# A change to a kernel

A Trainium2 kernel in raw Bass. Each change is traced through the code before it is run; then its result is given, and at the end why.

## The inputs

From the reference program:

~~~python
kernel_name = 'mk_recurrent_d2_jaxref_r8_2ba5a2'
~~~

The reference program's inputs, by name, type and shape:

~~~text
L0_attn_x: float32 [2, 1024, 128]
L0_attn_Wq: float32 [128, 128]
L0_attn_bq: float32 [128]
L0_attn_Wk: float32 [128, 128]
L0_attn_bk: float32 [128]
L0_attn_Wv: float32 [128, 128]
L0_attn_bv: float32 [128]
L0_attn_Wp: float32 [128, 128]
L0_attn_bp: float32 [128]
L0_attn_bias_table: float32 [249, 16]
L0_attn_temperature: float32 [1]
L0_ffn_router_w: float32 [8, 128]
L0_ffn_expert_bias: float32 [8]
L0_ffn_w1: float32 [8, 256, 128]
L0_ffn_w3: float32 [8, 256, 128]
L0_ffn_w2: float32 [8, 128, 256]
L0_ffn_sw1: float32 [2, 256, 128]
L0_ffn_sw3: float32 [2, 256, 128]
L0_ffn_sw2: float32 [2, 128, 256]
L1_attn_W_Q: float32 [128, 128]
L1_attn_W_K: float32 [128, 128]
L1_attn_W_V: float32 [128, 128]
L1_attn_W_O: float32 [128, 128]
L1_ffn_ln1_w: float32 [128]
L1_ffn_ln1_b: float32 [128]
L1_ffn_ln2_w: float32 [128]
L1_ffn_ln2_b: float32 [128]
L1_ffn_smha_sim: float32 [128, 8]
L1_ffn_smha_gates: float32 [8]
L1_ffn_q_proj: float32 [8, 128, 128]
L1_ffn_k_proj: float32 [8, 128, 128]
L1_ffn_v_proj: float32 [8, 128, 128]
L1_ffn_o_proj: float32 [8, 128, 128]
L1_ffn_moe_sim: float32 [128, 8]
L1_ffn_moe_gates: float32 [8]
L1_ffn_w1: float32 [8, 128, 128]
L1_ffn_w2: float32 [8, 128, 128]
~~~

## The kernel

This version passes the check below. Parts that the changes do not touch are left out, as marked.

~~~python
import math
from contextlib import ExitStack
import concourse.bass as bass
from concourse import mybir
F32 = mybir.dt.float32
BF16 = mybir.dt.bfloat16
ALU = mybir.AluOpType
ACT = mybir.ActivationFunctionType
AX = mybir.AxisListType
P = 128
C = 128
BATCH, SEQ = 2, 1024
TOK = BATCH * SEQ
NT = TOK // P
NC = TOK // 512
HEADS, HD = 16, 8
HG = 4
NG = HEADS // HG
GROUPS = BATCH * NG
KT = SEQ // P
PARTS = 3
STACK = PARTS * PARTS * HD
HID = 256
EXP = 8
FFN_SEQ = EXP + 2
REL = 249
DREV = 384
NEG = -1.0e30
LN_EPS = 1e-5
class Chain:
    def __init__(self, eng, sem):
        self.eng, self.sem, self.n, self.term = eng, sem, 0, 0
    def link(self, ins):
        self.n += 1
        ins.then_inc(self.sem, 1)
        self.eng.wait_ge(self.sem, self.term + self.n)
    def enter(self, it, per):
        self.start, self.per, self.term = self.n, per, it * per
    def leave(self, iters):
        assert self.n - self.start == self.per, (self.n - self.start, self.per)
        self.n, self.term = self.start + self.per * iters, 0
def t_steps(layer):
    if layer == 0:
        return [(h, k, 0) for h in range(2) for k in range(KT)]
    return [(h, k, max(0, k - 4 * h) * P) for h in range(2) for k in range(4 * h + 4)]
def s_units(layer):
    order = list(range(2, KT)) + [0, 1]
    return [(j, q, SEQ if layer == 0 else (q + 1) * P) for q in order for j in range(HG)]
def ring_plan(layer, carry, s_phase, t_phase):
    steps = t_steps(layer)
    n = len(steps)
    plan = [[] for _ in range(n)]
    first_of_half1 = next(i for i, s in enumerate(steps) if s[0] == 1)
    if carry:
        plan[1].append(("R", 1))
    if t_phase:
        plan[first_of_half1 + 1].append(("R", 0))
    if s_phase:
        units = s_units(layer)
        span = n - 2 if t_phase else n
        total, done, at = sum(u[2] for u in units), 0, 0
        for u in units:
            while at < span - 1 and done >= total * (at + 1) / span:
                at += 1
            plan[at].append(("S", u))
            done += u[2]
        plan[span - 1].append(("M",))
    return plan
def block_net(nc, a, out):
    ctx = ExitStack()
    with ctx:
        def sb(name, shape, dt=F32):
            return ctx.enter_context(nc.sbuf_tensor(name, shape, dt))
        def sem(name):
            return ctx.enter_context(nc.semaphore(name))
        def dram(name, shape, dt):
            return nc.dram_tensor(name, shape, dt).ap()
# ... lines 78 to 81 left out
        PS = ctx.enter_context(nc.psum_tensor("PS", [P, 8 * 512], F32))
        def bank(n, lo=0, hi=512):
            return PS[:, n * 512 + lo:n * 512 + hi]
        xT = sb("xT", [P, TOK])
# ... lines 86 to 89 left out
        sel = sb("sel", [P, P])
# ... lines 91 to 99 left out
        router = sb("router", [P, 3, EXP])
        simsq = sb("simsq", [P, 2, EXP])
        cols = sb("cols", [P, 10])
        bvb = sb("bvb", [P, C])
        erow = sb("erow", [P, 3, EXP])
        small = sb("small", [P, 10, NT])
        gl = sb("gl", [P, 3, 160])
        combT = sb("combT", [P, P])
        mx = sb("mx", [P, HG * KT])
        mres = sb("mres", [HG * KT, P])
        mrow = sb("mrow", [HG * KT, PARTS, P], BF16)
        fw = sb("fw", [P, 6 * 1024])
        arena = sb("arena", [P, 144 * 256])
        def at(kib, size):
            return arena[:, kib * 256:(kib + size) * 256]
        def bf(kib, size):
            return at(kib, size).bitcast(BF16)
        stack = {n: bf(k, 16).rearrange("p (s j t) -> p s j t", s=2, j=HG)
                 for n, k in (("Sq", 0), ("Sk", 16), ("Tq", 32), ("Tk", 48))}
        V = at(64, 8).rearrange("p (g k c) -> p g k c", g=GROUPS, k=KT)
# ... lines 120 to 122 left out
        Osb = at(96, 4).rearrange("p (s q) -> p s q", s=2)
        OT = at(100, 32).rearrange("p (g q) -> p g q", g=GROUPS)
# ... lines 125 to 153 left out
        PT = at(128, 16).rearrange("p (k q) -> p k q", k=KT)
# ... lines 155 to 172 left out
        qk_stored = [sem(f"qk_stored{l}") for l in range(2)]
        drev_ready, drev_stored = sem("drev_ready"), sem("drev_stored")
        lg_ps, gx_ready, ge_ready, comb_ready, cb_ps, cb_ev = (sem(n) for n in (
            "lg_ps", "gx_ready", "ge_ready", "comb_ready", "cb_ps", "cb_ev"))
        comb_stored = sem("comb_stored")
        sq_ready, gate_exp, gneg = sem("sq_ready"), sem("gate_exp"), sem("gneg")
        f_w = [sem(f"f_w{s}") for s in range(2)]
        f_c = [sem(f"f_c{s}") for s in range(2)]
        h_ps, a_made, g_made, y_done, y_ev = (sem(n) for n in ("h_ps", "a_made", "g_made", "y_done", "y_ev"))
        att = [{n: sem(f"{n}{l}") for n in (
            "ones_set", "s_ld0", "s_ld1", "t_ld0", "t_ld1", "h_ld0", "h_ld1", "m_ld",
            "ring_full", "ring_free", "st_ps", "e_done", "av_done", "o_ev", "m_ready", "ot_done", "v_staged", "pj_ps", "pj_ev")}
            for l in range(2)]
        rw_in, rw2_in = sem("rw_in"), sem("rw2_in")
        x_made, x_used, x_ev, vt_ps, vt_ev = (sem(n) for n in ("x_made", "x_used", "x_ev", "vt_ps", "vt_ev"))
        s1_ps, s1_max, s1_exp, s1_p, pt_ps, pt_ev, o1_ps, o1_ev = (sem(n) for n in (
            "s1_ps", "s1_max", "s1_exp", "s1_p", "pt_ps", "pt_ev", "o1_ps", "o1_ev"))
        ox_made, ox_used, hs_ev = sem("ox_made"), sem("ox_used"), sem("hs_ev")
        i_ps, i_gelu, i_g, i_used, moe_ps, moe_ev = (sem(n) for n in ("i_ps", "i_gelu", "i_g", "i_used", "moe_ps", "moe_ev"))
        fin_silu, fin_x, fin_ps, fin_ev, stored = (sem(n) for n in ("fin_silu", "fin_x", "fin_ps", "fin_ev", "stored"))
        W_LOADS = 28
        NS = [len(t_steps(l)) for l in range(2)]
        UNITS = len(s_units(0)) + 1
        def ring_base(G):
            return UNITS if isinstance(G, int) and G == 0 else (G - 1) * (UNITS + 2) + (2 * UNITS + 1)
        def ring_after_s(G):
            return UNITS if isinstance(G, int) and G == 0 else (G - 1) * (UNITS + 2) + (2 * UNITS + 1)
        def groups(eng, body, chain=None, per=0):
            body(0, 0, False, True)
            with eng.Fori(0, 3) as it:
                if chain:
                    chain.enter(it, per)
                body(it * 2 + 1, 1, True, True)
                body(it * 2 + 2, 0, True, True)
            if chain:
                chain.leave(3)
            body(GROUPS - 1, 1, True, False)
        block = ctx.enter_context(nc.Block())
        @block.sync
        def _(sp):
# ... lines 213 to 217 left out
            for l in range(2):
                for dst, src in ((wq, ("L0_attn_Wq", "L1_WQT")), (wk, ("L0_attn_Wk", "L1_WKT")), (wv, ("L0_attn_Wv", "L1_WVT"))):
                    sp.dma_start(dst[:, l, :], a[src[l]]).then_inc(w_in, 16)
                    n += 1
                w_v = a[("L0_attn_Wp", "L1_WOT")[l]].rearrange("(g j d) c -> j d g c", g=NG, j=HG)
                for j in range(HG):
                    sp.dma_start(wo[32 * j:32 * j + HD, l, :, :], w_v[j]).then_inc(w_in, 16)
                    n += 1
            for k, name in enumerate(("router_T", "L1_ffn_smha_sim", "L1_ffn_moe_sim")):
# ... lines 227 to 242 left out
            def store_qk(l):
                for which, sp32, dr, order in ((0, qsp, q_dram[l], (0, 1, 2, 0, 1)), (1, ksp, k_dram[l], (0, 1, 2))):
                    sp.wait_ge(split_done, 2 * l + which + 1)
                    for n_, part in enumerate(order):
                        for b in range(BATCH):
                            dst = dr[b * NG:(b + 1) * NG, :, n_, :, :].rearrange("g j d t -> (g j) d t")
                            sp.dma_start(dst, sp32[:, part, b * SEQ:(b + 1) * SEQ]).then_inc(qk_stored[l], 16)
            def load_stack(l, which, G, parity):
                ld = att[l][f"{which.lower()}_ld{parity}"]
                for j in range(HG):
                    for name, dr, np_, step in (("q", q_dram[l], PARTS + 2, 1), ("k", k_dram[l], PARTS, 0)):
                        src = bass.AP(tensor=dr.tensor, offset=G * (HG * np_ * HD * SEQ) + j * np_ * HD * SEQ,
                                      ap=[[step * HD * SEQ, PARTS], [SEQ, PARTS * HD], [1, SEQ]])
                        sp.dma_start(stack[which + name][0:STACK, parity, j, :], src).then_inc(ld, 16)
            def load_bias(G, parity):
                for j in range(HG):
                    src = bass.AP(tensor=drev_dram.tensor, offset=G * (HG * PARTS * DREV) + j * PARTS * DREV,
                                  ap=[[1, P], [DREV, PARTS], [1, 256]])
                    sp.dma_start(Hst[:, parity, j, :, :], src).then_inc(att[0][f"h_ld{parity}"], 16)
            def load_max(l, G, parity):
                A = att[l]
                sp.wait_ge(A["m_ready"], G + 1)
                for part in range(PARTS):
                    dst = stack["Tq"][STACK + part:STACK + part + 1, parity, :, :].rearrange("p j (q t) -> p (j q) t", t=P)
                    sp.dma_start(dst, mrow[:, part, :]).then_inc(A["m_ld"], 16)
            def attention_loads(l):
                A = att[l]
                sp.wait_ge(A["ones_set"], 1)
                sp.wait_ge(qk_stored[l], 16 * 16)
                if l == 0:
                    sp.wait_ge(drev_stored, 16 * PARTS * BATCH)
                load_stack(l, "S", 0, 0)
                if l == 0:
                    load_bias(0, 0)
                load_stack(l, "T", 0, 0)
                load_stack(l, "S", 1, 1)
                if l == 0:
                    load_bias(1, 1)
                load_stack(l, "T", 1, 1)
            def attention_feed(l):
                A = att[l]
                NSJ = NS[l] * HG
                def feed(G, parity, first, s_next, t_next):
                    load_max(l, G, parity)
                    if not first and t_next:
                        sp.wait_ge(A["st_ps"], G * NSJ)
                        if l == 0:
                            load_bias(G + 1, 1 - parity)
                    if s_next:
                        sp.wait_ge(A["ring_full"], ring_after_s(G))
                        load_stack(l, "S", G + 2, parity)
                    if not first and t_next:
                        load_stack(l, "T", G + 1, 1 - parity)
                feed(0, 0, True, True, False)
                with sp.Fori(0, 2) as it:
                    feed(it * 2 + 1, 1, False, True, True)
                    feed(it * 2 + 2, 0, False, True, True)
                feed(5, 1, False, True, True)
                feed(6, 0, False, False, True)
                feed(7, 1, False, False, False)
            store_qk(0)
            sp.wait_ge(drev_ready, 1)
            for part in range(PARTS):
                for b in range(BATCH):
                    dst = drev_dram[b * NG:(b + 1) * NG, :, part, :].rearrange("g j n -> (g j) n")
                    sp.dma_start(dst, dpart[:, part, :]).then_inc(drev_stored, 16)
            sp.wait_ge(cb_ev, 1)
            sp.dma_start(comb_dram[0], combT[:, :]).then_inc(comb_stored, 16)
            sp.wait_ge(comb_stored, 16)
            sp.wait_ge(qk_stored[0], 16 * 16)
            comb_rows = comb_dram[0].rearrange("(e t) k -> e (t k)", e=EXP)
            def load_gate(e, slot):
                sp.dma_start(cwb[:, slot, :], comb_rows[e].partition_broadcast(P)).then_inc(f_c[slot], 16)
            load_gate(0, 1)
            def next_expert(n, slot, routed):
                sp.wait_ge(y_done, n * 8 + 8)
                sp.dma_start(fw0[:, slot, 0:768], a["ffn_w"][n + 2]).then_inc(f_w[slot], 16)
                if routed:
                    load_gate(n + 1, slot)
# ... lines 322 to 327 left out
            attention_feed(0)
            sp.wait_ge(y_ev, NC)
            for n_, name in enumerate(("q_proj", "k_proj", "v_proj", "o_proj", "w1", "w2")):
                sp.dma_start(fw[:, n_ * 1024:(n_ + 1) * 1024].rearrange("p (e c) -> p e c", e=EXP),
# ... lines 332 to 337 left out
            sp.wait_ge(comb_stored, 32)
            sp.wait_ge(att[1]["pj_ev"], NC)
            rows = comb_dram[1].rearrange("(e t) k -> e (t k)", e=EXP)
            for e in range(EXP):
# ... lines 342 to 349 left out
            for c in range(NC):
                sp.wait_ge(fin_ev, c + 1)
                sp.dma_start(o_v[:, 4 * c:4 * c + 4, :], otok[:, 4 * c:4 * c + 4, :]).then_inc(stored, 16)
            sp.wait_ge(stored, 16 * NC)
        @block.gpsimd
        def _(pool):
# ... lines 356 to 375 left out
            def attention(l):
                A = att[l]
                if l == 0:
                    pool.wait_ge(split_done, 2)
                    pool.wait_ge(cb_ev, 1)
                else:
                    pool.wait_ge(cb_ev, 2)
                pool.wait_ge(v_ev, 4 * (l + 1))
                own.link(g.memset(Vst[:, :, :, :, :], 0.0))
                own.link(g.memset(Vst[:, :, :, :, HD:HD + 1], 1.0))
                g.memset(stack["Tk"][64:96, :, :, :], 1.0).then_inc(A["ones_set"], 1)
                pool.wait_ge(A["ones_set"], 1)
                def stage(G, parity, carry, s_phase):
                    if carry:
                        pool.wait_ge(A["av_done"], (G - 1) * NS[l])
                    src = V[:, G, :, :].rearrange("p k (j c) -> p k j c", j=HG)
                    g.tensor_copy(Vst[:, parity, :, :, 0:HD], src).then_inc(A["v_staged"], 1)
                groups(pool, stage)
            attention(0)
            attention(1)
        @block.scalar
        def _(act):
            s = nc.scalar
            def copies(first, dst, count_from):
                for c in range(NC):
                    act.wait_ge(tr_ps, count_from + c + 1)
                    s.activation(dst(c), bank(first + c), ACT.Copy).then_inc(tr_ev, 1)
            def split_hi(l):
                for n, (src, dst) in enumerate(((q32, qsp), (k32, ksp))):
                    act.wait_ge(q_ev if n == 0 else k_ev, 4 * (l + 1))
                    s.activation(dst[:, 0, :], src, ACT.Copy).then_inc(hi_done, 1)
                for n, (src, dst) in enumerate(((q32, qsp), (k32, ksp))):
                    act.wait_ge(rest_done, 2 * l + n + 1)
                    s.activation(dst[:, 1, :], src, ACT.Copy).then_inc(mid_done, 1)
            def gate_exps(n):
                act.wait_ge(gx_ready, n)
                s.activation(gated[:, :, :], gated[:, :, :], ACT.Exp).then_inc(ge_ready, 1)
            def attention(l):
                A = att[l]
                steps = t_steps(l)
                n_exp = len(steps) * HG
                def evac(G, half):
                    if half == 0:
                        act.wait_ge(A["av_done"], G * len(steps) + sum(1 for x in steps if x[0] == 0))
                    else:
                        act.wait_ge(A["av_done"], (G + 1) * len(steps))
                    s.activation(Osb[:, half, :], bank(7), ACT.Copy).then_inc(A["o_ev"], 1)
                def body(G, parity, carry, s_phase):
                    first_of_half1 = next(i for i, x in enumerate(steps) if x[0] == 1)
                    for i, (h, kt, off) in enumerate(steps):
                        for j in range(HG):
                            m = HG * i + j
                            act.wait_ge(A["st_ps"], G * n_exp + m + 1)
                            if i >= 2:
                                act.wait_ge(A["av_done"], G * len(steps) + i - 1)
                            elif carry:
                                act.wait_ge(A["av_done"], G * len(steps) + i - 1)
                            w = 512 - off
                            s.activation(Pr[:, m % 8, 0:w], bank(4 + m % 3, 0, w), ACT.Exp).then_inc(A["e_done"], 1)
                        if i == 0 and carry:
                            act.wait_ge(A["ring_free"], ring_base(G))
                            evac(G - 1, 1)
                        if i == first_of_half1:
                            if carry:
                                act.wait_ge(A["ring_free"], ring_base(G))
                            evac(G, 0)
                groups(act, body)
                act.wait_ge(A["ring_free"], ring_base(GROUPS - 1) + 2)
                evac(GROUPS - 1, 1)
            def root_var(n):
                act.wait_ge(var_ready, n)
                s.activation(small[:, 2, :], small[:, 1, :], ACT.Sqrt).then_inc(rstd_ready, 1)
            def root_squares(n):
                act.wait_ge(ss_ready, n)
                s.activation(gl[:, n, 128:152], gl[:, n, 128:152], ACT.Sqrt).then_inc(norm_ready, 1)
# ... lines 451 to 460 left out
            s.activation(gl[:, 0, 0:2 * EXP], erow[:, 1:3, :].rearrange("p a e -> p (a e)"), ACT.Exp, scale=-1.0).then_inc(gate_exp, 1)
            def silu_units(n_term, base):
                for u in range(8):
                    act.wait_ge(h_ps, n_term + base + u + 1)
                    if not (isinstance(n_term, int) and base + u < 2):
                        act.wait_ge(g_made, n_term + base + u - 1)
                    s.activation(fa[:, u % 2, :], bank(2 * (u % 2)), ACT.Silu).then_inc(a_made, 1)
            silu_units(0, 0)
# ... lines 469 to 473 left out
            for c in range(NC):
                s.activation(n1T[:, 512 * c:512 * (c + 1)], bank(4 + c), ACT.Silu).then_inc(y_ev, 1)
            attention(0)
            copies(4, lambda c: xtok[:, 4 * c:4 * c + 4, :].rearrange("p t c -> p (t c)"), 8)
# ... lines 478 to 492 left out
            for c in range(NC):
                act.wait_ge(att[1]["pj_ps"], c + 1)
                if c == 0:
                    act.wait_ge(att[1]["v_staged"], GROUPS)
                s.activation(sT1[:, 512 * c:512 * (c + 1)], bank(c), ACT.Copy).then_inc(att[1]["pj_ev"], 1)
            with act.Fori(0, BATCH) as b:
                act.wait_ge(x_used, b * EXP + EXP)
# ... lines 500 to 534 left out
        def _(dve):
            own = Chain(dve, dve_own)
            v = nc.vector
            mean, var, rs, dd = small[:, 0, :], small[:, 1, :], small[:, 2, :], small[:, 3, :]
            def layer_norm(n, src, dst, ready=None):
                for t in range(NT):
                    if ready and t % 4 == 0:
# ... lines 542 to 557 left out
            def split_rest(l):
                for n, (src, dst) in enumerate(((q32, qsp), (k32, ksp))):
                    dve.wait_ge(hi_done, 2 * l + n + 1)
                    v.tensor_tensor(src, src, dst[:, 0, :], ALU.subtract).then_inc(rest_done, 1)
                for n, (src, dst) in enumerate(((q32, qsp), (k32, ksp))):
                    dve.wait_ge(mid_done, 2 * l + n + 1)
                    v.tensor_tensor(dst[:, 2, :], src, dst[:, 1, :], ALU.subtract).then_inc(split_done, 1)
            def per_token(x):
                return x.unsqueeze(2).to_broadcast([P, NT, EXP])
            def per_expert(x):
                return x.unsqueeze(1).to_broadcast([P, NT, EXP])
            def gate(n):
# ... lines 570 to 593 left out
                v.tensor_tensor(comb[:, :, :].rearrange("p e t -> p t e"), gated[:, :, :], per_token(small[:, 9, :]),
                                ALU.mult).then_inc(comb_ready, 1)
                dve.wait_ge(cb_ps, n + 1)
                v.tensor_copy(combT[:, :], bank((1, 5, 5)[n], 0, P)).then_inc(cb_ev, 1)
            def gate_logits(n):
                dve.wait_ge(lg_ps, n + 1)
                v.tensor_copy(gl[:, n, 0:152], bank(4, 0, 152)).then_inc(ss_ready, 1)
                dve.wait_ge(norm_ready, n)
                own.link(v.tensor_scalar(gl[:, n, 128:152], gl[:, n, 128:152], 1e-12, None, ALU.max))
                own.link(v.reciprocal(gl[:, n, 128:152], gl[:, n, 128:152]))
                raw = gl[:, n, 0:128].rearrange("p (t e) -> p t e", e=EXP)
                own.link(v.tensor_tensor(lg[:, :, :], raw, per_token(gl[:, n, 128:144]), ALU.mult))
                own.link(v.tensor_tensor(lg[:, :, :], lg[:, :, :], per_expert(gl[:, n, 144:152]), ALU.mult))
                own.link(v.tensor_tensor(lg[:, :, :], lg[:, :, :], per_expert(erow[:, n, :]), ALU.subtract))
            def attention(l):
                A = att[l]
                def unit(U, parity, what):
                    dve.wait_ge(A["ring_full"], U + 1)
                    lo = 1024 * parity
                    if what[0] == "S":
                        j, q, w = what[1]
                        v.reduce_max(mx[:, j * KT + q:j * KT + q + 1], PS[:, lo:lo + w], axis=AX.X).then_inc(A["ring_free"], 1)
                    elif what[0] == "R":
                        G, half = what[1]
                        dst = OT[:, G, 512 * half:512 * (half + 1)]
                        v.reciprocal(dst, PS[:, lo:lo + 512]).then_inc(A["ring_free"], 1)
                        dve.wait_ge(A["ring_free"], U + 1)
                        v.tensor_tensor(dst, dst, Osb[:, half, :], ALU.mult).then_inc(A["ot_done"], 1)
                    else:
                        G = what[1]
                        n = HG * KT
                        src = PS[0:n, lo:lo + P]
                        if not (isinstance(G, int) and G == 0):
                            dve.wait_ge(A["m_ld"], G * 48)
                        own.link(v.tensor_scalar(mrow[:, 0, :], src, -1.0, None, ALU.mult))
                        v.scalar_tensor_tensor(mres[:, :], src, -1.0, mrow[:, 0, :], ALU.mult, ALU.subtract).then_inc(A["ring_free"], 1)
                        dve.wait_ge(A["ring_free"], U + 1)
                        own.link(v.tensor_copy(mrow[:, 1, :], mres[:, :]))
                        v.tensor_tensor(mrow[:, 2, :], mres[:, :], mrow[:, 1, :], ALU.subtract).then_inc(A["m_ready"], 1)
                def units(G, U, parity, plan):
                    n = 0
                    for step in plan:
                        for what in step:
                            if what[0] == "R":
                                what = ("R", (G - 1 if what[1] else G, what[1]))
                            if what[0] == "M":
                                what = ("M", G + 1)
                            unit(U + n, (parity + n) % 2, what)
                            n += 1
                def body(G, parity, carry, s_phase):
                    base = ring_base(G)
                    base_parity = ring_base(2 - parity if carry else 0) % 2
                    units(G, base, base_parity, ring_plan(l, carry, s_phase, True))
                units(-1, 0, 0, ring_plan(l, False, True, False))
                groups(dve, body, own, 4)
                last = ring_base(GROUPS - 1) + 2
                unit(last, last % 2, ("R", (GROUPS - 1, 1)))
            def x_ready(c):
                dve.wait_ge(x_in[c], 16)
            layer_norm(1, xtok, ztok, x_ready)
            dve.wait_ge(w_in, 16 * (W_LOADS + 1))
            own.link(v.tensor_scalar(qscale, temp, 0.1, 10.0, ALU.max, ALU.min))
            own.link(v.tensor_scalar(qscale, qscale, math.sqrt(C), None, ALU.mult))
            own.link(v.reciprocal(qscale, qscale))
            for c in range(NC):
                dve.wait_ge(q_ps, c + 1)
                v.tensor_scalar(q32[:, 512 * c:512 * (c + 1)], bank(4 + c), bq, qscale, ALU.add, ALU.mult).then_inc(q_ev, 1)
            def values(l, first):
                for c in range(NC):
                    dve.wait_ge(v_ps, 4 * l + c + 1)
                    b, k0 = c // 2, 4 * (c % 2)
                    dst = V[:, b * NG:(b + 1) * NG, k0:k0 + 4, :].rearrange("p g k c -> p k g c")
                    src = bank(first + c).rearrange("p (k g c) -> p k g c", k=4, g=NG)
                    if l == 0:
                        bias = bvb[:, :].rearrange("p (g c) -> p g c", g=NG).unsqueeze(1).to_broadcast([P, 4, NG, 32])
                        v.tensor_tensor(dst, src, bias, ALU.add).then_inc(v_ev, 1)
                    else:
                        v.tensor_copy(dst, src).then_inc(v_ev, 1)
            values(0, 4)
            split_rest(0)
# ... lines 674 to 688 left out
            own.link(v.reciprocal(erow[:, 1:3, :].rearrange("p a e -> p (a e)"), gl[:, 0, 0:2 * EXP]))
            v.tensor_tensor(simsq[:, :, :], router[:, 1:3, :], router[:, 1:3, :], ALU.mult).then_inc(gneg, 1)
            def ffn_units(n_term, base, slot, routed):
                for u in range(8):
                    U = base + u
# ... lines 694 to 712 left out
            for c in range(NC):
                dve.wait_ge(att[0]["pj_ps"], c + 1)
                part = slice(512 * c, 512 * (c + 1))
                dve.wait_ge(y_ev, c + 1)
                own.link(v.scalar_tensor_tensor(n1T[:, part], bank(c), bp, n1T[:, part], ALU.add, ALU.mult))
                v.tensor_tensor(xT[:, part], xT[:, part], n1T[:, part], ALU.add).then_inc(att[0]["pj_ev"], 1)
            layer_norm(2, xtok, ztok, lambda c: dve.wait_ge(tr_ev, 8 + c + 1))
            dve.wait_ge(z_ready, 8)
            layer_norm(3, ztok, zz)
            for c in range(NC):
                dve.wait_ge(q_ps, 4 + c + 1)
                v.tensor_scalar(q32[:, 512 * c:512 * (c + 1)], bank(c), 1.0 / math.sqrt(HD), None, ALU.mult).then_inc(q_ev, 1)
            values(1, 0)
            split_rest(1)
            gate_logits(1)
            gate(1)
            attention(1)
            dve.wait_ge(att[1]["pj_ev"], NC)
            dve.wait_ge(rw_in, 16 * EXP)
            with dve.Fori(0, BATCH) as b:
                own.enter(b, 16)
                tok = bass.ds(b * SEQ, SEQ)
                for e in range(EXP):
                    if e >= 2:
                        dve.wait_ge(x_used, b * EXP + e - 1)
                    v.tensor_tensor(Xe[:, e % 2, :], n1T[:, tok], rwb[:, e, tok], ALU.mult).then_inc(x_made, 1)
                dve.wait_ge(x_used, b * EXP + EXP)
                for c in range(2):
# ... lines 741 to 760 left out
                for e in range(EXP):
                    if e == 0:
                        dve.wait_ge(o1_ev, b * 2 + 2)
                    if e >= 2:
                        dve.wait_ge(ox_used, b * EXP + e - 1)
                    v.tensor_tensor(Xe[:, e % 2, :], attnT[:, tok], rwb[:, e, tok], ALU.mult).then_inc(ox_made, 1)
                dve.wait_ge(ox_used, b * EXP + EXP)
                for c in range(2):
# ... lines 769 to 775 left out
            with dve.Fori(0, BATCH) as b:
                for u in range(2 * EXP):
                    e, c = u // 2, u % 2
                    dve.wait_ge(i_gelu, b * 16 + u + 1)
                    if u >= 4:
                        dve.wait_ge(i_used, b * 16 + u - 3)
                    v.tensor_tensor(gg[:, u % 4, :], ga[:, u % 4, :], rwb[:, e, bass.ds(b * SEQ + 512 * c, 512)], ALU.mult).then_inc(i_g, 1)
                dve.wait_ge(i_used, b * 16 + 16)
                for c in range(2):
# ... lines 785 to 792 left out
        def _(pe):
            def mm(out_, lhsT, rhs, start=True, stop=True):
                return nc.tensor.matmul(out_, lhsT, rhs, start=start, stop=stop)
            def transposes(src, first, ready):
                for c in range(NC):
                    ready(c)
                    for k in range(4):
                        ins = nc.tensor.transpose(bank(first + c, P * k, P * (k + 1)), src(4 * c + k), ident[:, :])
                    ins.then_inc(tr_ps, 1)
            def project(l, w, first, done, ready):
                for c in range(NC):
                    ready(c)
                    mm(bank(first + c), w[:, l, :], xnT[:, 512 * c:512 * (c + 1)]).then_inc(done, 1)
            def project_v(l, first, ready):
                for c in range(NC):
                    ready(c)
                    for k in range(4):
                        t = 4 * c + k
                        ins = mm(bank(first + c, P * k, P * (k + 1)), xnT[:, t * P:(t + 1) * P], wv[:, l, :])
                    ins.then_inc(v_ps, 1)
            def comb_T(n, b_):
                pe.wait_ge(comb_ready, n + 1)
                nc.tensor.transpose(bank(b_, 0, P), comb[:, :, :].rearrange("p e t -> p (e t)"), ident[:, :]).then_inc(cb_ps, 1)
            def gate_products(n, srcT):
                pe.wait_ge(sq_ready, n)
                pe.wait_ge(gneg, 1)
                sq = zz.rearrange("p t c -> p (t c)")
                for t in range(NT):
                    mm(bank(4, 8 * t, 8 * t + 8), srcT[:, t * P:(t + 1) * P], router[:, n, :])
                    mm(bank(4, 128 + t, 129 + t), sq[:, t * P:(t + 1) * P], ones[:, 0:1])
                mm(bank(4, 144, 152), ones[:, :], simsq[:, n - 1, :]).then_inc(lg_ps, 1)
            def attention(l):
                A = att[l]
# ... lines 826 to 828 left out
                def s_unit(U, parity, j, q, w, slot):
                    lo = 1024 * parity
                    queries = stack["Sq"][0:STACK, slot, j, q * P:(q + 1) * P]
                    for k0 in range(0, w, 512):
                        k1 = min(w, k0 + 512)
                        extra = []
                        if l == 0 and q < 2 and k0 == 512:
                            h0 = 256 if q == 0 else 384
                            extra = [(h0, flip[:, :], Hst[:, slot, j, part, 0:512 - h0]) for part in range(PARTS)]
                        if l == 1 and k1 == w:
                            extra = [(k1 - k0 - P, identb[:, :], mask_qk[:, :])]
                        ins = mm(PS[:, lo + k0:lo + k1], queries, stack["Sk"][0:STACK, slot, j, k0:k1], stop=not extra)
                        for n, (c0, lhsT, rhs) in enumerate(extra):
                            ins = mm(PS[:, lo + k0 + c0:lo + k1], lhsT, rhs, start=False, stop=n == len(extra) - 1)
                    ins.then_inc(A["ring_full"], 1)
                def unit(U, parity, what, slot):
                    if not (isinstance(U, int) and U < 2):
                        pe.wait_ge(A["ring_free"], U - 1)
                    if what[0] == "S":
                        s_unit(U, parity, *what[1], slot)
                    elif what[0] == "R":
                        G, half = what[1]
                        pe.wait_ge(A["o_ev"], G * 2 + half + 1)
                        mm(PS[:, 1024 * parity:1024 * parity + 512], sel[:, :], Osb[:, half, :]).then_inc(A["ring_full"], 1)
                    else:
                        pe.wait_ge(A["ring_free"], U)
                        nc.tensor.transpose(PS[0:HG * KT, 1024 * parity:1024 * parity + P], mx[:, :], ident[:, :])\
                            .then_inc(A["ring_full"], 1)
                def st_step(G, i, parity, carry):
                    h, kt, off = steps[i]
                    for j in range(HG):
                        m = HG * i + j
                        if m >= 3:
                            pe.wait_ge(A["e_done"], G * n_st + m - 2)
                        elif carry:
                            pe.wait_ge(A["e_done"], G * n_st)
                        w = 512 - off
                        q0 = 512 * h + off
                        dst = bank(4 + m % 3, 0, w)
                        extra = []
                        if l == 0 and h == 0 and kt == KT - 2:
                            extra = [(0, Hst[:, parity, j, part, 0:P], flip[:, :]) for part in range(PARTS)]
                        if l == 0 and h == 0 and kt == KT - 1:
                            extra = [(q * P, Hst[:, parity, j, part, P * (1 - q):P * (2 - q)], flip[:, :])
                                     for q in range(2) for part in range(PARTS)]
                        if l == 1 and kt * P == q0:
                            extra = [(0, identb[:, :], mask_kq[:, :])]
                        ins = mm(dst, stack["Tk"][0:STACK + PARTS, parity, j, kt * P:(kt + 1) * P],
                                 stack["Tq"][0:STACK + PARTS, parity, j, q0:q0 + w], stop=not extra)
                        for n, (c0, lhsT, rhs) in enumerate(extra):
                            ins = mm(bank(4 + m % 3, c0, c0 + P), lhsT, rhs, start=False, stop=n == len(extra) - 1)
                        ins.then_inc(A["st_ps"], 1)
                def av_step(G, i, parity):
                    h, kt, off = steps[i]
                    pe.wait_ge(A["e_done"], G * n_st + HG * (i + 1))
                    if i == 0:
                        pe.wait_ge(A["v_staged"], G + 1)
                        if not (isinstance(G, int) and G == 0):
                            pe.wait_ge(A["o_ev"], G * 2)
                    if i == half0:
                        pe.wait_ge(A["o_ev"], G * 2 + 1)
                    last = i + 1 == len(steps) or steps[i + 1][0] != h
                    for j in range(HG):
                        ins = mm(PS[32 * j:32 * (j + 1), 7 * 512 + off:8 * 512], Vst[:, parity, kt, j, :],
                                 Pr[:, (HG * i + j) % 8, 0:512 - off], start=kt == 0, stop=last)
                    ins.then_inc(A["av_done"], 1)
                def body(G, parity, carry, s_phase):
                    plan = ring_plan(l, carry, s_phase, True)
                    U = 0
                    base = ring_base(G)
                    base_parity = ring_base(2 - parity if carry else 0) % 2
                    for i in range(len(steps)):
                        if i == 0:
                            wait_loads("t", G, parity)
                            pe.wait_ge(A["m_ld"], G * 48 + 48)
                            if s_phase:
                                wait_loads("s", G + 1, 1 - parity)
                                if l == 0:
                                    wait_bias(G + 1, 1 - parity)
                        st_step(G, i, parity, carry)
                        for what in plan[i]:
                            if what[0] == "R":
                                what = ("R", (G - 1 if what[1] else G, what[1]))
                            unit(base + U, (base_parity + U) % 2, what, 1 - parity)
                            U += 1
                        if i == 0 and carry:
                            av_step(G - 1, len(steps) - 1, 1 - parity)
                        if i > 0:
                            av_step(G, i - 1, parity)
                def wait_loads(which, G, parity):
                    pe.wait_ge(A[f"{which}_ld{parity}"], (G - parity) * 64 + 128)
                def wait_bias(G, parity):
                    pe.wait_ge(A[f"h_ld{parity}"], (G - parity) * 32 + 64)
                wait_loads("s", 0, 0)
                if l == 0:
                    wait_bias(0, 0)
                U = 0
                for step in ring_plan(l, False, True, False):
                    for what in step:
                        unit(U, U % 2, what, 0)
                        U += 1
                groups(pe, body)
                av_step(GROUPS - 1, len(steps) - 1, 1)
                last = ring_base(GROUPS - 1) + 2
                unit(last, last % 2, ("R", (GROUPS - 1, 1)), 0)
                pe.wait_ge(A["ot_done"], 2 * GROUPS)
                for c in range(NC):
                    for g in range(NG):
                        ins = mm(bank(c), wo[:, l, g, :], OT[:, (c // 2) * NG + g, 512 * (c % 2):512 * (c % 2 + 1)],
                                 start=g == 0, stop=g == NG - 1)
                    ins.then_inc(A["pj_ps"], 1)
            pe.wait_ge(const_done, 1)
            transposes(lambda t: xtok[:, t, :], 4, lambda c: pe.wait_ge(x_in[c], 16))
            transposes(lambda t: ztok[:, t, :], 0, lambda c: pe.wait_ge(z_ready, c + 1))
            pe.wait_ge(w_in, 16 * (W_LOADS + 1))
# ... lines 944 to 951 left out
            def up(n_term, U, u, slot, ready):
                if u == 0:
                    pe.wait_ge(f_w[slot], ready)
                if not (isinstance(n_term, int) and U < 2):
                    pe.wait_ge(g_made, n_term + U - 1)
                x = xnT[:, 512 * (u // 2):512 * (u // 2 + 1)]
                w0 = 128 * (u % 2)
                mm(bank(2 * (u % 2)), fw0[:, slot, w0:w0 + 128], x)
                mm(bank(2 * (u % 2) + 1), fw0[:, slot, 256 + w0:256 + w0 + 128], x).then_inc(h_ps, 1)
            def down(n_term, U, u, slot, first, last):
                pe.wait_ge(g_made, n_term + U + 1)
                w0 = 512 + 128 * (u % 2)
                mm(bank(4 + u // 2), fw0[:, slot, w0:w0 + 128], fg[:, u % 4, :], start=first and u % 2 == 0,
                   stop=last and u % 2 == 1).then_inc(y_done, 1)
            def expert(n_term, base, slot, ready, first=False, last=False, carry=False, flush=True):
                for u in range(8):
                    if u >= 2:
                        down(n_term, base + u - 2, u - 2, slot, first, last)
                    elif carry:
                        down(n_term, base + u - 2, 6 + u, 1 - slot, False, False)
                    up(n_term, base + u, u, slot, ready)
                if flush:
                    down(n_term, base + 6, 6, slot, first, last)
                    down(n_term, base + 7, 7, slot, first, last)
# ... lines 976 to 982 left out
            expert(0, 72, 1, 16 * 5, last=True)
            pe.wait_ge(y_ev, NC)
            attention(0)
            transposes(lambda t: xT[:, t * P:(t + 1) * P], 4, lambda c: pe.wait_ge(att[0]["pj_ev"], c + 1))
            transposes(lambda t: ztok[:, t, :], 0, lambda c: pe.wait_ge(z_ready, 4 + c + 1))
            transposes(lambda t: zz[:, t, :], 4, lambda c: pe.wait_ge(z_ready, 8 + c + 1))
# ... lines 989 to 997 left out
            pe.wait_ge(fw_in, 16 * 6)
            pe.wait_ge(att[1]["pj_ev"], NC)
            with pe.Fori(0, BATCH) as b:
                for e in range(EXP):
# ... lines 1002 to 1012 left out
                def scores(qt):
                    w = (qt + 1) * P
                    if qt >= 2:
                        pe.wait_ge(s1_p, b * KT + qt - 1)
                    lo = 1024 * (qt % 2)
                    for k0 in range(0, w, 512):
                        k1 = min(w, k0 + 512)
                        ins = mm(PS[:, lo + k0:lo + k1], qT[:, qt * P:(qt + 1) * P], kT[:, k0:k1], stop=k1 != w)
                    ins = mm(PS[:, lo + w - P:lo + w], identb[:, :], mask_qk[:, :], start=False)
                    ins.then_inc(s1_ps, 1)
                def p_transposes(qt):
                    pe.wait_ge(s1_p, b * KT + qt + 1)
                    if qt:
                        pe.wait_ge(pt_ev, b * KT + qt)
                    for k in range(qt + 1):
                        ins = nc.tensor.transpose(PS[:, 2048 + k * P:2048 + (k + 1) * P], P1[:, qt % 2, k * P:(k + 1) * P], ident[:, :])
                    ins.then_inc(pt_ps, 1)
                def values(half):
                    pe.wait_ge(pt_ev, b * KT + 4 * half + 4)
                    for kt in range(4 * half + 4):
                        off = max(0, kt - 4 * half) * P
                        ins = mm(bank(6 + half, off, 512), vtok[:, kt, :], PT[:, kt, off:512], start=kt == 0, stop=kt == 4 * half + 3)
                    ins.then_inc(o1_ps, 1)
# ... lines 1036 to 1072 left out
_NAMES = ["L0_attn_x", "L0_attn_Wq", "L0_attn_bq", "L0_attn_Wk", "L0_attn_bk", "L0_attn_Wv", "L0_attn_bv", "L0_attn_Wp",
# ... lines 1074 to 1076 left out
def kernel(**inputs):
# ... lines 1078 to 1086 left out
    def experts(w1, w3, w2):
        down = w2.transpose(0, 2, 1).reshape(w2.shape[0], 2, 128, 128).transpose(0, 2, 1, 3).reshape(w2.shape[0], 128, 256)
        return np.concatenate([w1.transpose(0, 2, 1), w3.transpose(0, 2, 1), down], axis=2)
# ... lines 1090 to 1094 left out
    for name, value in laid.items():
        value = np.ascontiguousarray(value)
        arrays["in_" + name] = value
        args[name] = nc.dram_tensor("in_" + name, value.shape, mybir.dt.from_np(value.dtype), kind="ExternalInput").ap()
    out = nc.dram_tensor("out_x", (BATCH, SEQ, C), F32, kind="ExternalOutput").ap()
# ... lines 1100 to 1103 left out
~~~

## The check

Each version is built for the chip and then run in the instruction-level simulator with its race detector on. The run must end, and the outputs must be finite and agree with the reference within bounds. A version can fail by a data race, a semaphore race, a deadlock, NaN or inf, wrong values, a read of memory that it has not written, or a refusal by the build. The simulator fills memory that was never written with NaN and refuses most reads of bytes that still belong to an earlier tile.

## Change 1, to the kernel above

~~~diff
--- before.py
+++ after.py
@@ -52,9 +52,11 @@
     plan = [[] for _ in range(n)]
     first_of_half1 = next(i for i, s in enumerate(steps) if s[0] == 1)
     if carry:
-        plan[1].append(("R", 1))
+        plan[3].append(("Q", 1))
+        plan[5].append(("R", 1))
     if t_phase:
-        plan[first_of_half1 + 1].append(("R", 0))
+        plan[first_of_half1 + 3].append(("Q", 0))
+        plan[first_of_half1 + 5].append(("R", 0))
     if s_phase:
         units = s_units(layer)
         span = n - 2 if t_phase else n
@@ -64,7 +66,7 @@
                 at += 1
             plan[at].append(("S", u))
             done += u[2]
-        plan[span - 1].append(("M",))
+        plan[span if t_phase else span - 1].append(("M",))
     return plan
 def block_net(nc, a, out):
     ctx = ExitStack()
@@ -106,6 +108,8 @@
         gl = sb("gl", [P, 3, 160])
         combT = sb("combT", [P, P])
         mx = sb("mx", [P, HG * KT])
+        sums = sb("sums", [P, 2, 16])
+        rsums = sb("rsums", [P, 2, 16])
         mres = sb("mres", [HG * KT, P])
         mrow = sb("mrow", [HG * KT, PARTS, P], BF16)
         fw = sb("fw", [P, 6 * 1024])
@@ -181,7 +185,7 @@
         h_ps, a_made, g_made, y_done, y_ev = (sem(n) for n in ("h_ps", "a_made", "g_made", "y_done", "y_ev"))
         att = [{n: sem(f"{n}{l}") for n in (
             "ones_set", "s_ld0", "s_ld1", "t_ld0", "t_ld1", "h_ld0", "h_ld1", "m_ld",
-            "ring_full", "ring_free", "st_ps", "e_done", "av_done", "o_ev", "m_ready", "ot_done", "v_staged", "pj_ps", "pj_ev")}
+            "ring_full", "ring_free", "st_ps", "e_done", "av_done", "o_ev", "m_ready", "v_staged", "sum_in0", "sum_in1", "sum_inv", "rrow_in", "pj_ps", "pj_ev")}
             for l in range(2)]
         rw_in, rw2_in = sem("rw_in"), sem("rw2_in")
         x_made, x_used, x_ev, vt_ps, vt_ev = (sem(n) for n in ("x_made", "x_used", "x_ev", "vt_ps", "vt_ev"))
@@ -282,17 +286,24 @@
             def attention_feed(l):
                 A = att[l]
                 NSJ = NS[l] * HG
+                def sums_back(G, half):
+                    sp.wait_ge(A["sum_inv"], G * 2 + (half + 1))
+                    sp.dma_start(Osb[HD:P:32, half, :].rearrange("j (c e) -> j c e", e=16), rsums[:, half, :]).then_inc(A["rrow_in"], 16)
                 def feed(G, parity, first, s_next, t_next):
                     load_max(l, G, parity)
-                    if not first and t_next:
+                    if l == 0 and not first and t_next:
                         sp.wait_ge(A["st_ps"], G * NSJ)
-                        if l == 0:
-                            load_bias(G + 1, 1 - parity)
+                        load_bias(G + 1, 1 - parity)
+                    if not first:
+                        sums_back(G - 1, 1)
+                    if l == 1 and not first and t_next:
+                        sp.wait_ge(A["st_ps"], G * NSJ)
                     if s_next:
                         sp.wait_ge(A["ring_full"], ring_after_s(G))
                         load_stack(l, "S", G + 2, parity)
                     if not first and t_next:
                         load_stack(l, "T", G + 1, 1 - parity)
+                    sums_back(G, 0)
                 feed(0, 0, True, True, False)
                 with sp.Fori(0, 2) as it:
                     feed(it * 2 + 1, 1, False, True, True)
@@ -300,6 +311,7 @@
                 feed(5, 1, False, True, True)
                 feed(6, 0, False, False, True)
                 feed(7, 1, False, False, False)
+                sums_back(GROUPS - 1, 1)
             store_qk(0)
             sp.wait_ge(drev_ready, 1)
             for part in range(PARTS):
@@ -385,12 +397,16 @@
                 own.link(g.memset(Vst[:, :, :, :, HD:HD + 1], 1.0))
                 g.memset(stack["Tk"][64:96, :, :, :], 1.0).then_inc(A["ones_set"], 1)
                 pool.wait_ge(A["ones_set"], 1)
-                def stage(G, parity, carry, s_phase):
-                    if carry:
-                        pool.wait_ge(A["av_done"], (G - 1) * NS[l])
+                def stage(G, parity):
                     src = V[:, G, :, :].rearrange("p k (j c) -> p k j c", j=HG)
                     g.tensor_copy(Vst[:, parity, :, :, 0:HD], src).then_inc(A["v_staged"], 1)
-                groups(pool, stage)
+                def body(G, parity, carry, s_phase):
+                    if s_phase:
+                        if carry:
+                            pool.wait_ge(A["av_done"], G * NS[l])
+                        stage(G + 1, 1 - parity)
+                stage(0, 0)
+                groups(pool, body)
             attention(0)
             attention(1)
         @block.scalar
@@ -420,6 +436,8 @@
                     else:
                         act.wait_ge(A["av_done"], (G + 1) * len(steps))
                     s.activation(Osb[:, half, :], bank(7), ACT.Copy).then_inc(A["o_ev"], 1)
+                    act.wait_ge(A["o_ev"], G * 2 + (half + 1))
+                    act.dma_start(sums[:, half, :], Osb[HD:P:32, half, :].rearrange("j (c e) -> j c e", e=16)).then_inc(A[f"sum_in{half}"], 16)
                 def body(G, parity, carry, s_phase):
                     first_of_half1 = next(i for i, x in enumerate(steps) if x[0] == 1)
                     for i, (h, kt, off) in enumerate(steps):
@@ -616,9 +634,7 @@
                     elif what[0] == "R":
                         G, half = what[1]
                         dst = OT[:, G, 512 * half:512 * (half + 1)]
-                        v.reciprocal(dst, PS[:, lo:lo + 512]).then_inc(A["ring_free"], 1)
-                        dve.wait_ge(A["ring_free"], U + 1)
-                        v.tensor_tensor(dst, dst, Osb[:, half, :], ALU.mult).then_inc(A["ot_done"], 1)
+                        v.tensor_tensor(dst, Osb[:, half, :], PS[:, lo:lo + 512], ALU.mult).then_inc(A["ring_free"], 1)
                     else:
                         G = what[1]
                         n = HG * KT
@@ -630,10 +646,16 @@
                         dve.wait_ge(A["ring_free"], U + 1)
                         own.link(v.tensor_copy(mrow[:, 1, :], mres[:, :]))
                         v.tensor_tensor(mrow[:, 2, :], mres[:, :], mrow[:, 1, :], ALU.subtract).then_inc(A["m_ready"], 1)
+                def invert(G, half):
+                    dve.wait_ge(A[f"sum_in{half}"], G * 16 + 16)
+                    v.reciprocal(rsums[:, half, :], sums[:, half, :]).then_inc(A["sum_inv"], 1)
                 def units(G, U, parity, plan):
                     n = 0
                     for step in plan:
                         for what in step:
+                            if what[0] == "Q":
+                                invert(G - 1 if what[1] else G, what[1])
+                                continue
                             if what[0] == "R":
                                 what = ("R", (G - 1 if what[1] else G, what[1]))
                             if what[0] == "M":
@@ -646,6 +668,7 @@
                     units(G, base, base_parity, ring_plan(l, carry, s_phase, True))
                 units(-1, 0, 0, ring_plan(l, False, True, False))
                 groups(dve, body, own, 4)
+                invert(GROUPS - 1, 1)
                 last = ring_base(GROUPS - 1) + 2
                 unit(last, last % 2, ("R", (GROUPS - 1, 1)))
             def x_ready(c):
@@ -848,15 +871,15 @@
                         s_unit(U, parity, *what[1], slot)
                     elif what[0] == "R":
                         G, half = what[1]
-                        pe.wait_ge(A["o_ev"], G * 2 + half + 1)
+                        pe.wait_ge(A["rrow_in"], G * 32 + 16 * half + 16)
                         mm(PS[:, 1024 * parity:1024 * parity + 512], sel[:, :], Osb[:, half, :]).then_inc(A["ring_full"], 1)
                     else:
                         pe.wait_ge(A["ring_free"], U)
                         nc.tensor.transpose(PS[0:HG * KT, 1024 * parity:1024 * parity + P], mx[:, :], ident[:, :])\
                             .then_inc(A["ring_full"], 1)
-                def st_step(G, i, parity, carry):
+                def st_step(G, i, parity, carry, heads):
                     h, kt, off = steps[i]
-                    for j in range(HG):
+                    for j in heads:
                         m = HG * i + j
                         if m >= 3:
                             pe.wait_ge(A["e_done"], G * n_st + m - 2)
@@ -905,16 +928,21 @@
                                 wait_loads("s", G + 1, 1 - parity)
                                 if l == 0:
                                     wait_bias(G + 1, 1 - parity)
-                        st_step(G, i, parity, carry)
-                        for what in plan[i]:
-                            if what[0] == "R":
-                                what = ("R", (G - 1 if what[1] else G, what[1]))
-                            unit(base + U, (base_parity + U) % 2, what, 1 - parity)
-                            U += 1
-                        if i == 0 and carry:
-                            av_step(G - 1, len(steps) - 1, 1 - parity)
-                        if i > 0:
-                            av_step(G, i - 1, parity)
+                        todo = [w for w in plan[i] if w[0] != "Q"]
+                        for j in range(HG):
+                            st_step(G, i, parity, carry, (j,))
+                            if j == 1:
+                                if i == 0 and carry:
+                                    av_step(G - 1, len(steps) - 1, 1 - parity)
+                                if i > 0:
+                                    av_step(G, i - 1, parity)
+                            now = len(todo) if j == HG - 1 else 0 if j == 1 and len(todo) < 3 else 1
+                            for what in todo[:now]:
+                                if what[0] == "R":
+                                    what = ("R", (G - 1 if what[1] else G, what[1]))
+                                unit(base + U, (base_parity + U) % 2, what, 1 - parity)
+                                U += 1
+                            todo = todo[now:]
                 def wait_loads(which, G, parity):
                     pe.wait_ge(A[f"{which}_ld{parity}"], (G - parity) * 64 + 128)
                 def wait_bias(G, parity):
@@ -931,7 +959,7 @@
                 av_step(GROUPS - 1, len(steps) - 1, 1)
                 last = ring_base(GROUPS - 1) + 2
                 unit(last, last % 2, ("R", (GROUPS - 1, 1)), 0)
-                pe.wait_ge(A["ot_done"], 2 * GROUPS)
+                pe.wait_ge(A["ring_free"], last + 1)
                 for c in range(NC):
                     for g in range(NG):
                         ins = mm(bank(c), wo[:, l, g, :], OT[:, (c // 2) * NG + g, 512 * (c % 2):512 * (c % 2 + 1)],
~~~

### Trace

1. The diff, hunk by hunk.
- `ring_plan`: `("Q", …)` entries at plan[3] and half1+3; R moves to plan[5] and half1+5; M moves to plan[span] in the t phase.
- `sums`, `rsums`: SBUF, [128, 2, 16] each, 256 bytes per partition together.
- Semaphores: `ot_done` goes; `sum_in0`, `sum_in1`, `sum_inv`, `rrow_in` come, per layer.
- SP: `sums_back` writes rows 8, 40, 72, 104 of `Osb`; in layer 1 the `st_ps` wait moves behind it.
- Pool: `stage(G + 1, 1 - parity)` runs one group ahead.
- ACT: `evac` waits for its own copy, then a DMA moves the sum rows to `sums`.
- DVE: `invert`; R becomes one multiply; R's `ring_free` wait goes.
- PE: R waits on `rrow_in`; `st_step` is split by head with `av_step` and ring units between; the tail waits on `ring_free`.

2. Plan indices and ring counts. Layer 0 has 16 steps with half 1 from 8: Q0 at 11, R0 at 13, span 14, M at plan[14]. Layer 1 has 12 steps with half 1 from 4: Q0 at 7, R0 at 9, span 10, M at plan[10]. All are in range, and M follows every S, which end by span-1. UNITS is 33. The prologue gives 33 units, body 0 gives 34, so base(1)=67=2*33+1; later bodies give 35, body 7 gives 2. DVE skips Q with `continue` before `n += 1`, and PE filters Q out, so both keep the same U and parity. M's two `own.link` calls per body still make 4 per trip.

3. Does PE's slicing of `todo` change the order or drop a unit? With one entry, j=0 takes it. With two, j=0 takes one, j=1 none, j=2 one. With more, each head takes one and j=3 takes the rest. Order is kept and nothing remains. Closed by `now = len(todo) if j == HG - 1`.

4. Operand shapes. `Osb[HD:P:32, half, :]` is 4 partitions of 512, seen as [4, 32, 16]; `sums[:, half, :]` is [128, 16]; both hold 2048 elements. Element (j, c, e) lands in partition 32j+c, and `sums_back` uses the same mapping backwards. The Trainium skill's DMA page warns about non-leading dims that step partitions; here only dim 0 does (step 32), and c and e stay in the row. The kernel's `load_stack` already pairs [3, 24, 1024] with [72, 1024]. ACT and SP may issue DMAs. R's multiply has one PSUM and one SBUF input; legal.

5. Arithmetic. `sel` formerly spread the sum row over each 32-row block before the reciprocal. Now that row holds 1/sum, spread the same way, and `Osb * PS` gives O/sum in rows 0..7. Row 8 of `OT` changes from 1 to 1/sum². How `sel` and the unused `wo` rows are filled is left out; the old row 8 was a nonzero 1, so a nonzero weight there would already have added to the projection. The new value is finite. Sums are positive, since the exponentials are shifted by the row maxima.

6. Is the `Osb` copy visible to PE without the `o_ev` wait? ACT waits `o_ev >= G * 2 + (half + 1)`, then issues the DMA; `sum_in{half}` leads to DVE, `sum_inv` to SP, `rrow_in` to PE. That chain orders the copy, the row read, the row write and the matmul. DVE's own read of `Osb` follows `ring_full`.

7. Reuse of `Osb`, `sums`, `rsums`. evac(G-1,1) in body G waits `ring_free >= ring_base(G)`, covering R(G-2,1) in body G-1. evac(G,0) waits the same and covers R(G-1,0). `ring_free` is now raised by the multiply that reads `Osb`. The final evac(7,1) waits base(7)+2, covering R(6,1). The old `sums` was read before `sum_inv`, upstream of that R; the old `rsums` was read before `rrow_in`, also upstream. Closed.

8. `rrow_in` is shared by both halves: can a later DMA's partial increments meet an earlier wait? The skill's DMA page warns of two DMAs in flight on one semaphore. sums_back(0,1) needs `sum_inv >= 2`, from invert(0,1) at body 1 plan[3]. DVE reaches that after R(0,0) in body 0, whose `ring_full` follows PE's wait `rrow_in >= 16`. Likewise invert(1,0) comes after R(0,1), whose PE wait is 32. So only one is in flight. Last: 7*32+16+16=256 = 16 DMAs. Each `sum_in` also has its next DMA behind the previous invert. `sum_inv` rises in the order (0,0), (0,1), (1,0)…, as SP waits.

9. SP deadlock, first trips. feed(0): load_max(0), `ring_full >= 33`, S(2), then sums_back(0,0), which needs Q at plan[11]/[7] of body 0. PE body 0 needs T(0), max 0, S(1) and bias 1, all issued earlier. feed(1): load_max(1) needs M of body 0, which follows R(0,0), already fed. Layer 0 then loads bias 2 before sums_back(0,1), as `wait_bias(2, 0)` at body 1 step 0 requires; S(2) came in feed(0), T(1) in the initial loads. Layer 1 needs no bias, so its moved `st_ps` wait delays S(3) and T(2), which body 2 wants, and what follows them, but not sums_back(0,1). A middle trip, feed(4), has the same relations; feed(7) does sums_back(6,1) and (7,0), then (7,1) follows. No cycle.

10. ACT, DVE and PE in body G. DVE stops at Q1 in plan[3] for evac(G-1,1), which needs step-0 scores, `av_done >= G*n` and all body G-1 units freed. PE issues the last AV at step 0 after head 1, and units of plan[0..2] precede Q on DVE, so PE reaches this point. PE's R at step 5 waits on the DMA back, whose chain needs nothing later from PE. For Q0, evac(G,0) needs step half0's scores and AV(half0-1), issued three steps earlier. Closed.

11. The split score step. AV(i-1) after head 1 needs `e_done` to 4i, all from scores already issued. Head 2 of step i needs the exp of m-3, from the previous step. Exps at step i need AV(i-2), issued at step i-1. Banks 4..6 still wait `m - 2`; with carry, m<3 waits all prior exps. AV(half0) waits `o_ev` 2G+1. Score matmuls between AV steps use other banks than 7, so accumulation is undisturbed.

12. Pool. stage(0,0), then body(0) stages group 1 into an untouched slot; body(G) stages G+1 after `av_done >= G * NS[l]`, when slot 1-parity's owner G-1 is done. Stages total 1+7=8, matching ACT's wait for GROUPS.

13. Tail. `ring_free >= last + 1` is reached by the final multiply; all increments are on DVE in order, so every `OT` write precedes the projection. `invert(7,1)` precedes the last R; evac(7,1) waits only for earlier units. Space grows 256 bytes and net semaphores by 6; neither total can be formed from the printed lines.

14. Weighing. No fault was found. The riskiest access is SP's write of reciprocals into rows of `Osb`, closed by `pe.wait_ge(A["rrow_in"], G * 32 + 16 * half + 16)` and ACT's `ring_free` waits. What remains open is the builder's handling of the stepped partition slice. The forecast is a pass.

Verdict before the run: it passes the check (chance of passing: 84 in 100).

### Result

The version passed the check.

## Why change 1 passed

A near version failed with a semaphore race:

~~~text
SemaphoreRace: Activation (I-3255) increments semaphore 191:sum_in1 from 224 to 240 and is not ordered after DVE (I-5170)'s wait for it >= 224, which can be met by Activation (I-3202) (incremented it to 224) and also by this update: on hardware the wait may pass after either.
~~~

From that version to this one (the hunks that bear on the fault; 3 others are left out):

~~~diff
--- before.py
+++ after.py
@@ -186,5 +186,5 @@
         att = [{n: sem(f"{n}{l}") for n in (
             "ones_set", "s_ld0", "s_ld1", "t_ld0", "t_ld1", "h_ld0", "h_ld1", "m_ld",
-            "ring_full", "ring_free", "st_ps", "e_done", "av_done", "o_ev", "m_ready", "v_staged", "rrow_zero", "sum_in", "sum_inv", "rrow_in", "pj_ps", "pj_ev")}
+            "ring_full", "ring_free", "st_ps", "e_done", "av_done", "o_ev", "m_ready", "v_staged", "sum_in0", "sum_in1", "sum_inv", "rrow_in", "pj_ps", "pj_ev")}
             for l in range(2)]
         rw_in, rw2_in = sem("rw_in"), sem("rw2_in")
@@ -444,5 +438,5 @@
                     s.activation(Osb[:, half, :], bank(7), ACT.Copy).then_inc(A["o_ev"], 1)
                     act.wait_ge(A["o_ev"], G * 2 + (half + 1))
-                    act.dma_start(sums[:, half, :], Osb[HD:P:32, half, :].rearrange("j (c e) -> j c e", e=16)).then_inc(A["sum_in"], 16)
+                    act.dma_start(sums[:, half, :], Osb[HD:P:32, half, :].rearrange("j (c e) -> j c e", e=16)).then_inc(A[f"sum_in{half}"], 16)
                 def body(G, parity, carry, s_phase):
                     first_of_half1 = next(i for i, x in enumerate(steps) if x[0] == 1)
@@ -653,6 +647,6 @@
                         own.link(v.tensor_copy(mrow[:, 1, :], mres[:, :]))
                         v.tensor_tensor(mrow[:, 2, :], mres[:, :], mrow[:, 1, :], ALU.subtract).then_inc(A["m_ready"], 1)
-                def invert(n, half):
-                    dve.wait_ge(A["sum_in"], n * 16 + 16)
+                def invert(G, half):
+                    dve.wait_ge(A[f"sum_in{half}"], G * 16 + 16)
                     v.reciprocal(rsums[:, half, :], sums[:, half, :]).then_inc(A["sum_inv"], 1)
                 def units(G, U, parity, plan):
@@ -661,5 +655,5 @@
                         for what in step:
                             if what[0] == "Q":
-                                invert(G * 2 - what[1], what[1])
+                                invert(G - 1 if what[1] else G, what[1])
                                 continue
                             if what[0] == "R":
@@ -675,5 +669,5 @@
                 units(-1, 0, 0, ring_plan(l, False, True, False))
                 groups(dve, body, own, 4)
-                invert(2 * GROUPS - 1, 1)
+                invert(GROUPS - 1, 1)
                 last = ring_base(GROUPS - 1) + 2
                 unit(last, last % 2, ("R", (GROUPS - 1, 1)))
~~~

The place that broke in the near version is the copy of the sum rows to `sums`. ACT issues one DMA per evacuated half, and DVE waits for it in `invert`. The near version counted both halves on one `sum_in`. Its layer-1 semaphore prints as `sum_in1`.

The wait `n * 16 + 16` with n=13 is 224, so it belongs to group 6, half 1. The increment from 224 to 240 is likely the DMA of `evac(7, 0)`. In layer 1 that evacuation comes at step 4, while PE meets the `rrow_in` wait of R only at step 5. Group 7 has no S units to hold PE back, and ACT waits only for `ring_base(G)`. Nothing orders that DMA after the `invert` of group 6, half 1, or after the completion of the DMA for which that `invert` waits.

Here `A[f"sum_in{half}"]` and `G * 16 + 16` count each half alone. The next half-0 DMA waits for `ring_base(G)`, which covers R of the previous group's half 0. Half 1 is held likewise, at the end by `ring_base(GROUPS - 1) + 2`. Each R follows its `invert` on DVE.

The rule is in the message, and the Trainium skill's DMA page agrees: two DMAs in flight on one semaphore can meet a wait early, so each slot in flight needs its own where the next DMA is not ordered after the wait or after the DMAs that it counts.

The trace in hindsight. The forecast was right. Step 8 decided it: "Each `sum_in` also has its next DMA behind the previous invert." The `ring_free` waits that make this true are set out in step 7. Step 8 does not say that one shared `sum_in` would have raced at layer 1's step 4. One sentence of step 3 is false: "With more, each head takes one and j=3 takes the rest" does not hold for exactly three entries. After j=0 takes one, two remain, so `j == 1 and len(todo) < 3` gives j=1 none, and j=2 and j=3 take one each. Order is still kept and nothing remains, so the conclusion of step 3 stands. The recounts hold: base(1)=67, the last `rrow_in` value 256, 8 stages, 256 bytes and 6 more semaphores. Step 5 left the filling of `sel` and the unused `wo` rows open, and step 13 the space totals. For this run the pass settles these and the stepped partition slice. A chip was not run.

To carry over. When DMAs for two buffer halves report completion, check for each wait that the next DMA on the same semaphore is issued only after that wait or after the DMAs that it counts have completed, above all in the group that lacks the other work, and give each half its own semaphore where it is not.
